# A change to a kernel

A Trainium2 kernel in raw Bass. Each change is traced through the code before it is run; then its result is given, and at the end why.

## The inputs

From the reference program:

~~~python
kernel_name = 'mk_early_fusion_d2_tok_img1024_r4_8a9f63'
~~~

The reference program's inputs, by name, type and shape:

~~~text
x: float32 [32, 3, 96, 96]
txt: float32 [32, 32, 256]
L0_tok_W: float32 [256, 768]
L0_tok_b: float32 [256]
L0_attn_Wq: float32 [256, 256]
L0_attn_bq: float32 [256]
L0_attn_Wk: float32 [256, 256]
L0_attn_bk: float32 [256]
L0_attn_Wv: float32 [256, 256]
L0_attn_bv: float32 [256]
L0_attn_Wo: float32 [256, 256]
L0_attn_bo: float32 [256]
L0_ffn_router_w: float32 [64, 256]
L0_ffn_e_bias: float32 [64]
L0_ffn_Wg: float32 [64, 256, 128]
L0_ffn_Wu: float32 [64, 256, 128]
L0_ffn_Wd: float32 [64, 128, 256]
L0_ffn_SWg: float32 [256, 256]
L0_ffn_SWu: float32 [256, 256]
L0_ffn_SWd: float32 [256, 256]
L1_attn_W_A: float32 [16, 256]
L1_attn_W_V: float32 [256, 256]
L1_attn_W_O: float32 [256, 256]
L1_attn_b_O: float32 [256]
L1_ffn_W1: float32 [8, 256, 1024]
L1_ffn_b1: float32 [8, 1024]
L1_ffn_W2: float32 [8, 1024, 256]
L1_ffn_b2: float32 [8, 256]
L1_ffn_Wr: float32 [256, 8]
L1_ffn_br: float32 [8]
~~~

## The kernel

This version passes the check below. Parts that the changes do not touch are left out, as marked.

~~~python
import concourse.bass as bass
from concourse import mybir
from contextlib import ExitStack
import numpy as np
P = 128
D = 256
DC = D // P
B = 32
NPATCH = 36
NTXT = 32
S = NPATCH + NTXT
T = B * S
# ... lines 13 to 28 left out
STRIPS, PER = P // STRIP, STRIP // HD
# ... lines 30 to 116 left out
def early_fusion(nc, a, out, upto=99):
    ctx = ExitStack()
    with ctx:
        k = {}
        def sb(name, shape, dt=fp32, stack=ctx):
            return stack.enter_context(nc.sbuf_tensor(name, shape, dt))
# ... lines 123 to 125 left out
        _, at = constants()
# ... lines 127 to 132 left out
        _, w2, b1, b2 = late_weights
        attn = dict(wq=w2[:, 0, 0:2, :], wk=w2[:, 0, 2:4, :], wv=w2[:, 0, 4:6, :], bq=b1[:, 0, 0:2], bk=b1[:, 0, 2:4],
# ... lines 135 to 137 left out
        k.update(out=out, stage_sems=[], h=h, xn=xn, xT=xT, cst=cst, sb=sb, logit1=logit1, late=late, attn=attn,
                 late_weights=late_weights, x_rows_1=x_rows_1, h_rows_1=h_rows_1)
# ... lines 140 to 161 left out
def embed_and_norm(nc, a, k):
# ... lines 163 to 167 left out
    with ExitStack() as st:
# ... lines 169 to 191 left out
        with nc.Block() as block:
            @block.sync
            def _(sp):
# ... lines 195 to 204 left out
                for name in ("wq", "wk", "wv"):
# ... lines 206 to 327 left out
def window_attention(nc, a, k, m, aT, wo):
# ... lines 329 to 337 left out
    with ExitStack() as st:
        sb = lambda n, s, d=fp32: k["sb"](f"wa_{n}", s, d, st)
        wq, wk, wv, bq, bk, bv = (k["attn"][n] for n in ("wq", "wk", "wv", "bq", "bk", "bv"))
# ... lines 341 to 358 left out
        pscore = st.enter_context(nc.psum_tensor("wa_scores", [P, STRIPS, 512], fp32))
        pturn = st.enter_context(nc.psum_tensor("wa_turn", [P, 512], fp32))
        pout = st.enter_context(nc.psum_tensor("wa_out", [P, 512], fp32))
        pjob = st.enter_context(nc.psum_tensor("wa_job", [P, 512], fp32))
        plast = st.enter_context(nc.psum_tensor("wa_last", [P, 512], fp32))
        pl_score = pscore[:, 0, P:P + S]
        pl_main, pl_tail = plast[:, 0:P], plast[0:ABLK * LAST, P:2 * P]
        pl_out, pl_sum = plast[:, 2 * P:3 * P], plast[:, 3 * P:3 * P + 16]
        (vals_set, tails_set, keys_spread, scored, masked, peaked, shifted, exped, summed, inverted, normalised, turned, turn_moved,
         weighted, placed, jobs_done, jobs_moved, l_spread, l_masked, l_peaked, l_negated, l_exped, l_inverted, l_rows, l_ready,
         l_turned, l_moved, l_weighted, l_picked, l_summed, l_placed) = sems(
            nc, k, "wa", "vals_set tails_set keys_spread scored masked peaked shifted exped summed inverted normalised turned turn_moved "
# ... lines 371 to 383 left out
        def pair_cols(unit, cols):
            first = unit // DC % (ABLK // 2) * 2
            return lambda x: x.rearrange("p (n t) -> p n t", t=S)[:, first:first + 2, cols]
        with nc.Block() as block:
            @block.sync
            def _(sp):
                sp.dma_start(wo[:, :, :], a["wo"]).then_inc(m["routing_in"], 16)
                sp.dma_start(m["router"][:, :, :], a["router"]).then_inc(m["routing_in"], 16)
                sp.dma_start(m["e_bias"][:, :], a["e_bias"].broadcast_to([P, E0])).then_inc(m["routing_in"], 16)
                sp.dma_start(m["up"][:, :, :], a["shared_up"]).then_inc(m["routing_in"], 16)
                sp.dma_start(m["down"][:, :, :], a["shared_down"]).then_inc(m["routing_in"], 16)
            @block.gpsimd
            def _(pool):
                nc.gpsimd.memset(vals[:, :, :, :, :], 0.0).then_inc(vals_set, 1)
                def spread(unit):
                    c = unit % DC
                    pool.wait_ge(jobs_moved, done_by(unit, f"k{c}"))
                    if unit >= 2:
                        pool.wait_ge(scored, unit - 1)
                    keys = pair_cols(unit, slice(0, HALF))(kT[:, unit // ABLK % 2, c, :])
                    for i in range(2):
                        ins = nc.gpsimd.tensor_tensor(
                            kheads[:, unit % 2, i, :, :], keys[:, i, :].unsqueeze(1).broadcast_to([P, PER, HALF]),
                            const("head_of").unsqueeze(2).broadcast_to([P, PER, HALF]), ALU.mult)
                    ins.then_inc(keys_spread, 1)
                def shift(unit):
                    pool.wait_ge(peaked, unit + 1)
                    nc.gpsimd.tensor_tensor(probs[:, unit % 4, :, :], probs[:, unit % 4, :, :],
                                            peak[:, unit % 2, :].unsqueeze(2).broadcast_to([P, HC, HALF]),
                                            ALU.subtract).then_inc(shifted, 1)
                def normalise(unit):
                    pool.wait_ge(inverted, unit + 1)
                    nc.gpsimd.tensor_tensor(probs[:, unit % 4, :, :], probs[:, unit % 4, :, :],
                                            inv[:, unit % 2, :].unsqueeze(2).broadcast_to([P, HC, HALF]),
                                            ALU.mult).then_inc(normalised, 1)
                def last_spread(pair):
                    unit = 2 * pair
                    pool.wait_ge(jobs_moved, done_by(unit, "q1"))
                    if pair >= 2:
                        pool.wait_ge(scored, 2 * (pair - 2) + 1)
                    for c in range(DC):
                        queries = pair_cols(unit, slice(HALF, S))(qT[:, unit // ABLK % 2, c, :])
                        ins = nc.gpsimd.tensor_tensor(
                            lq[:, pair % 2, c, :, :, :], queries.unsqueeze(2).broadcast_to([P, 2, HC, LAST]),
                            const("head8").unsqueeze(1).unsqueeze(3).broadcast_to([P, 2, HC, LAST]), ALU.mult)
                    ins.then_inc(l_spread, 1)
                def last_normalise(pair):
                    pool.wait_ge(l_inverted, pair + 1)
                    if pair:
                        pool.wait_ge(l_turned, pair)
                    nc.gpsimd.tensor_tensor(lrows[:, :], const("row_tail"), linv[:, 0:1].broadcast_to([P, 10]), ALU.mult)                        .then_inc(l_rows, 1)
                    pool.wait_ge(l_rows, pair + 1)
                    nc.gpsimd.tensor_tensor(ltail[:, :, :], lprob[:, pair % 2, HALF:S].unsqueeze(1).broadcast_to([P, ABLK, LAST]),
                                            lrows[:, pair % 2 * 4:pair % 2 * 4 + 4].unsqueeze(2)
                                            .broadcast_to([P, ABLK, LAST]), ALU.mult)
                    nc.gpsimd.tensor_tensor(lmain[:, :, :], lprob[:, pair % 2, 0:HALF].unsqueeze(1).broadcast_to([P, 2, HALF]),
                                            lrows[:, 8:10].unsqueeze(2).broadcast_to([P, 2, HALF]),
                                            ALU.mult).then_inc(l_ready, 1)
                spread(0)
                spread(1)
                last_spread(0)
                for step in range(STEPS + 1):
                    even = step % 2 == 0
                    if step < STEPS:
                        shift(step)
                    if step >= 1:
                        normalise(step - 1)
                    if even and 2 <= step <= STEPS:
                        last_normalise(step // 2 - 1)
                    if not even and (step + 1) // 2 < NPAIR:
                        last_spread((step + 1) // 2)
                    if step + 2 < STEPS:
                        spread(step + 2)
            @block.tensor
            def _(pe):
                def project(w, c, blk, into):
                    for kc in range(DC):
                        mm = nc.tensor.matmul(into[:, 0:CB], w[:, kc, c * P:(c + 1) * P], xT[:, kc, blk * CB:(blk + 1) * CB],
                                              start=(kc == 0), stop=(kc == DC - 1))
                    mm.then_inc(jobs_done, 1)
                def keep_running(n):
                    for _ in range(n):
                        nc.tensor.matmul(pjob[:, 0:D], wq[:, 0, 0:P], wq[:, 1, :], start=True, stop=True)
                def do_job(blk, kind):
                    pe.wait_ge(jobs_moved, job_at[blk, kind])
                    if kind[0] in "qk":
                        project(wq if kind[0] == "q" else wk, int(kind[1]), blk, pjob)
                        return
                    if kind == "vt":
                        pe.wait_ge(tails_set, 1)
                        for kc in range(DC):
                            mm = nc.tensor.matmul(pjob[0:ABLK * LAST, 0:D], tails[:, kc, blk * ABLK:(blk + 1) * ABLK, :]
                                                  .rearrange("p n t -> p (n t)"), wv[:, kc, :],
                                                  start=(kc == 0), stop=(kc == DC - 1))
                        mm.then_inc(jobs_done, 1)
                        return
                    for n in range(2):
                        first = blk * CB + (2 * int(kind[1]) + n) * S
                        for kc in range(DC):
                            for odd in range(2):
                                mm = nc.tensor.matmul(pjob[odd * HALF:(odd + 1) * HALF, n * P:(n + 1) * P],
                                                      xT[:, kc, first:first + HALF], wv[:, kc, odd * P:(odd + 1) * P],
                                                      start=(kc == 0), stop=(kc == DC - 1))
                    mm.then_inc(jobs_done, 1)
                def score(unit):
                    c, slot = unit % DC, unit // ABLK % 2
                    pe.wait_ge(keys_spread, unit + 1)
                    pe.wait_ge(jobs_moved, done_by(unit, f"q{c}"))
                    if unit:
                        pe.wait_ge(masked, unit)
                        pe.wait_ge(l_masked, (unit + 1) // 2)
                    queries = pair_cols(unit, slice(0, HALF))(qT[:, slot, c, :])
                    for i in range(2):
                        for g in range(STRIPS):
                            strip = slice(g * STRIP, (g + 1) * STRIP)
                            mm = nc.tensor.matmul(pscore[i * HALF:(i + 1) * HALF, g, 0:P], queries[strip, i, :],
                                                  kheads[strip, unit % 2, i, :, :].rearrange("p m n -> p (m n)"),
                                                  start=True, stop=True)
                    if c == 0:
                        pair = unit // 2
                        pe.wait_ge(l_spread, pair + 1)
                        pe.wait_ge(jobs_moved, done_by(unit, "k1"))
                        for i in range(2):
                            for cc in range(DC):
                                keys = pair_cols(unit, slice(0, S))(kT[:, slot, cc, :])
                                at = (i * DC + cc) * LROWS
                                mm = nc.tensor.matmul(pl_score[at:at + LROWS, :],
                                                      lq[:, pair % 2, cc, i, :, :].rearrange("p h q -> p (h q)"), keys[:, i, :],
                                                      start=True, stop=True)
                    mm.then_inc(scored, 1)
                def turn(unit):
                    pe.wait_ge(normalised, unit + 1)
                    if unit:
                        pe.wait_ge(turn_moved, unit)
                    for two in range(HC // 2):
                        mm = nc.tensor.transpose(pturn[:, two * P:(two + 1) * P],
                                                 probs[:, unit % 4, 2 * two:2 * two + 2, :].rearrange("p h n -> p (h n)"), ident)
                    mm.then_inc(turned, 1)
                def weigh(unit):
                    c, slot, pair = unit % DC, unit // ABLK % 2, unit // DC % (ABLK // 2)
                    pe.wait_ge(turn_moved, unit + 1)
                    pe.wait_ge(jobs_moved, done_by(unit, f"v{pair}"))
                    if unit:
                        pe.wait_ge(placed, unit)
                    for i in range(2):
                        for two in range(HC // 2):
                            mm = nc.tensor.matmul(pout[two * STRIP:(two + 1) * STRIP, i * HALF:(i + 1) * HALF],
                                                  vals[:, slot, 2 * pair + i, c * (HC // 2) + two, :],
                                                  probsT[:, unit % 2, two, i, :], start=True, stop=True)
                    mm.then_inc(weighted, 1)
                def last_turn(pair):
                    pe.wait_ge(l_ready, pair + 1)
                    if pair:
                        pe.wait_ge(l_placed, pair)
                    nc.tensor.transpose(pl_main, lmain[:, :, :].rearrange("p o n -> p (o n)"), ident)
                    nc.tensor.transpose(pl_tail, ltail[:, :, :].rearrange("p n q -> p (n q)"), ident).then_inc(l_turned, 1)
                def last_weigh(pair):
                    slot, first = pair // 2 % 2, pair % 2 * 2
                    pe.wait_ge(l_moved, pair + 1)
                    pe.wait_ge(jobs_moved, done_by(2 * pair, "vt"))
                    for i in range(2):
                        for c in range(DC):
                            at = (i * DC + c) * LROWS
                            nc.tensor.matmul(pl_out[at:at + LROWS, :], lmainT[:, at:at + LROWS],
                                             vals[:, slot, first + i, c * (HC // 2):(c + 1) * (HC // 2), :]
                                             .rearrange("p t n -> p (t n)"), start=True, stop=False)
                            mm = nc.tensor.matmul(pl_out[at:at + LROWS, :], ltailT[:, at:at + LROWS],
                                                  vtail[:, slot, c * P:(c + 1) * P], start=False, stop=True)
                    mm.then_inc(l_weighted, 1)
                def last_sum(pair):
                    pe.wait_ge(l_picked, pair + 1)
                    nc.tensor.matmul(pl_sum, lout[:, :, :].rearrange("p h n -> p (h n)"), const("row_sel"),
                                     start=True, stop=True).then_inc(l_summed, 1)
                pe.wait_ge(w_in, 96)
                for (blk, kind), into in zip(FIRST, (pout, pjob, pturn, plast)):
                    project(wq if kind[0] == "q" else wk, int(kind[1]), blk, into)
                for step in range(STEPS + 3):
                    jobs = jobs_of(step)
                    if step < STEPS:
                        score(step)
                    if step >= 3:
                        weigh(step - 3)
                    if step >= 3 and step % 2 == 1:
                        last_weigh((step - 3) // 2)
                    for job in jobs[:1]:
                        do_job(*job)
                    if step >= STEPS:
                        keep_running(3)
                    if 0 <= step - 2 < STEPS:
                        turn(step - 2)
                    for job in jobs[1:]:
                        do_job(*job)
                    if 2 <= step < STEPS + 2 and step % 2 == 0:
                        last_turn(step // 2 - 1)
                    if step >= 3 and step % 2 == 1:
                        last_sum((step - 3) // 2)
                keep_running(3)
            @block.vector
            def _(dve):
                def mask(unit):
                    dve.wait_ge(scored, unit + 1)
                    if unit >= 4:
                        dve.wait_ge(turned, unit - 3)
                    nc.vector.tensor_tensor(probs[:, unit % 4, :, :].rearrange("p (g m) n -> p g m n", m=PER),
                                            pscore[:, :, 0:P].rearrange("p g (m n) -> p g m n", n=HALF),
                                            const("mask").unsqueeze(1).unsqueeze(1).broadcast_to([P, STRIPS, PER, HALF]),
                                            ALU.add).then_inc(masked, 1)
                def find_peak(unit):
                    dve.wait_ge(masked, unit + 1)
                    if unit >= 2:
                        dve.wait_ge(shifted, unit - 1)
                    nc.vector.tensor_reduce(peak[:, unit % 2, :], probs[:, unit % 4, :, :], AX.X, ALU.max).then_inc(peaked, 1)
                def add_up(unit):
                    dve.wait_ge(exped, unit + 1)
                    if unit:
                        dve.wait_ge(inverted, unit)
                    nc.vector.tensor_reduce(total[:, :], probs[:, unit % 4, :, :], AX.X, ALU.add).then_inc(summed, 1)
                def invert(unit):
                    dve.wait_ge(summed, unit + 1)
                    if unit >= 2:
                        dve.wait_ge(normalised, unit - 1)
                    nc.vector.reciprocal(inv[:, unit % 2, :], total[:, :]).then_inc(inverted, 1)
                def last_mask(pair):
                    if pair >= 2:
                        dve.wait_ge(l_ready, pair - 1)
                    nc.vector.tensor_tensor(lprob[:, pair % 2, :], pl_score, const("last_mask"), ALU.add).then_inc(l_masked, 1)
                def last_peak(pair):
                    dve.wait_ge(l_masked, pair + 1)
                    if pair:
                        dve.wait_ge(l_negated, pair)
                    nc.vector.tensor_reduce(lpeak[:, :], lprob[:, pair % 2, :], AX.X, ALU.max).then_inc(l_peaked, 1)
                def last_invert(pair):
                    dve.wait_ge(l_exped, pair + 1)
                    if pair:
                        dve.wait_ge(l_ready, pair)
                    nc.vector.reciprocal(linv[:, :], lsum[:, pair % 2:pair % 2 + 1]).then_inc(l_inverted, 1)
                def last_pick(pair):
                    dve.wait_ge(l_weighted, pair + 1)
                    if pair:
                        dve.wait_ge(l_summed, pair)
                    nc.vector.tensor_tensor(lout[:, :, :], pl_out.rearrange("p (h n) -> p h n", n=HD),
                                            const("row_head").unsqueeze(2).broadcast_to([P, HC, HD]), ALU.mult)\
                        .then_inc(l_picked, 1)
                nc.vector.tensor_copy(tails[:, :, :, :], xT[:, :, :].rearrange("p c (n t) -> p c n t", t=S)[:, :, :, HALF:S])                    .then_inc(tails_set, 1)
                for step in range(STEPS + 3):
                    even = step % 2 == 0
                    if step < STEPS:
                        mask(step)
                        if even:
                            last_mask(step // 2)
                        find_peak(step)
                        if even:
                            last_peak(step // 2)
                    if 1 <= step <= STEPS:
                        add_up(step - 1)
                        invert(step - 1)
                    if even and 2 <= step <= STEPS:
                        last_invert(step // 2 - 1)
                    if not even and step >= 3:
                        last_pick((step - 3) // 2)
            @block.scalar
            def _(act):
                scale = float(HD) ** -0.5
                def move_job(blk, kind, src=pjob):
                    slot = blk % 2
                    act.wait_ge(jobs_done, job_at[blk, kind] + 1)
                    if kind[0] in "qk":
                        c = int(kind[1])
                        dst, bias = (qT, bq) if kind[0] == "q" else (kT, bk)
                        nc.scalar.activation(dst[:, slot, c, :], src[:, 0:CB], ACT.Identity, bias=bias[:, c:c + 1])\
                            .then_inc(jobs_moved, 1)
                        return
                    if kind == "vt":
# ... lines 657 to 674 left out
                def move_turned(unit):
# ... lines 676 to 678 left out
                    nc.scalar.activation(probsT[:, unit % 2, :, :, :].rearrange("p t i n -> p (t i n)"), pturn[:, :], ACT.Copy)\
# ... lines 680 to 709 left out
                for (blk, kind), src in zip(FIRST, (pout, pjob, pturn, plast)):
# ... lines 711 to 903 left out
def join_and_route(nc, k, m, r, aT, wo):
# ... lines 905 to 911 left out
    with ExitStack() as rs:
# ... lines 913 to 932 left out
        pup = rs.enter_context(nc.psum_tensor("m0_pup", [P, 2, 512], fp32))
        pdown = rs.enter_context(nc.psum_tensor("m0_pdown", [P, 2, 512], fp32))
        pcount = rs.enter_context(nc.psum_tensor("m0_pcount", [P, 3, 512], fp32))
        ptable = rs.enter_context(nc.psum_tensor("m0_ptable", [P, 512], fp32))
        pproj, pturn = pup, pdown
# ... lines 938 to 944 left out
        with nc.Block() as block:
# ... lines 946 to 977 left out
            def _(act):
# ... lines 979 to 983 left out
                for n, (lo, hi) in enumerate(BATCHES):
                    act.wait_ge(measured, hi)
                    nc.scalar.activation(std[:, lo:hi], mv[:, lo:hi, 1], ACT.Sqrt, bias=eps[:, 0:1]).then_inc(rooted, 1)
                    for t in range(lo, hi):
                        act.wait_ge(turned, t + 1)
                        nc.scalar.activation(xT[:, :, t * P:(t + 1) * P],
                                             pturn[:, t % 2, 0:D].rearrange("p (c n) -> p c n", c=DC),
# ... lines 991 to 1009 left out
            def _(pe):
# ... lines 1011 to 1017 left out
                def turn(t):
# ... lines 1019 to 1021 left out
                    for c in range(DC):
                        mm = nc.tensor.transpose(pturn[:, t % 2, c * P:(c + 1) * P], xn[:, t, c * P:(c + 1) * P], ident)
# ... lines 1024 to 1218 left out
def expert_tiles_0(nc, a, k, ids, tile_expert_row, x_rows, y_rows, r, coef, wt):
# ... lines 1220 to 1235 left out
    with ExitStack() as es:
# ... lines 1237 to 1246 left out
        pturn = es.enter_context(nc.psum_tensor("x0_pturn", [P, 3, 512], fp32))
        pup = es.enter_context(nc.psum_tensor("x0_pup", [P, 3, 512], fp32))
        pdown = es.enter_context(nc.psum_tensor("x0_pdown", [P, 2, 512], fp32))
# ... lines 1250 to 1254 left out
        with nc.Block() as block:
# ... lines 1256 to 1306 left out
            def _(pe):
                def turn(n, s, bank):
                    pe.wait_ge(x_in[s], (n + 1) * 16)
                    for c in range(DC):
                        mm = nc.tensor.transpose(pturn[:, bank, c * P:(c + 1) * P], x[:, s, c * P:(c + 1) * P], ident)
# ... lines 1312 to 1364 left out
            def _(act):
                def move_turned(j, s, bank):
                    act.wait_ge(turned, j + 1)
                    nc.scalar.activation(xt[:, s, :], pturn[:, bank, 0:D], ACT.Copy).then_inc(turn_moved, 1)
# ... lines 1369 to 1451 left out
def roll_layer(nc, a, k, r, wt, y_rows, shared_up, shared_down):
# ... lines 1453 to 1491 left out
    with ExitStack() as st:
# ... lines 1493 to 1527 left out
        w1, w2, _, _ = k["late_weights"]
        with nc.Block() as block:
# ... lines 1530 to 1564 left out
            def _(pe):
# ... lines 1566 to 1635 left out
                def fill(g, n):
                    if 0 < g <= NG:
                        pe.wait_ge(zf_moved, g)
                    for _ in range(n):
                        nc.tensor.matmul(pz[:, 0:FILL], r["before_b"][:, :], filler[:, 0:FILL], start=True, stop=True)
# ... lines 1641 to 1647 left out
                def fill_mid(g, n):
                    if steady(g):
                        return
                    if not 0 <= g < NG:
                        return fill(g, n)
# ... lines 1653 to 1690 left out
                for i in range(STEPS):
# ... lines 1692 to 1697 left out
                    if has1:
                        fill(g1, WAITING.get(g1, 6))
# ... lines 1700 to 1704 left out
                    for t in ins[1:]:
                        if not steady(g1):
                            fill(g1, 2)
# ... lines 1708 to 1711 left out
                    if has1:
                        if not steady(g1):
                            fill(g1, 2)
                        mix_logits(g1)
                        values(g1, 0)
                    if has2 and not has1:
                        fill(g2 + 1, 6)
                        for p in halves(g2):
                            invert(g2, p)
                            fill(g2 + 1, 3)
                        project(g2)
                        for t in outs:
                            turn("out", t)
                            fill(g2 + 1, 2)
                        for t in outs:
                            choose(t, g1)
                        fill(g2 + 1, 10)
# ... lines 1729 to 2111 left out
def expert_tiles_1(nc, a, k, r, ids, ids_out, tile_expert_row, x_rows, w1, w2, guessed_in, gate_out):
# ... lines 2113 to 2125 left out
    with ExitStack() as es:
# ... lines 2127 to 2133 left out
        pturn = es.enter_context(nc.psum_tensor("x1_pturn", [P, R, 512], fp32))
        pup = es.enter_context(nc.psum_tensor("x1_pup", [P, R, FC1 // HB, 512], fp32))
        pdown = es.enter_context(nc.psum_tensor("x1_pdown", [P, R, 512], fp32))
# ... lines 2137 to 2143 left out
        with nc.Block() as block:
# ... lines 2145 to 2215 left out
            def _(pe):
                def turn(j):
# ... lines 2218 to 2221 left out
                    for c in range(DC):
                        mm = nc.tensor.transpose(pturn[:, s, c * P:(c + 1) * P], x[:, s, c * P:(c + 1) * P], ident)
# ... lines 2224 to 2267 left out
            def _(act):
                for j in range(SLOTS1):
# ... lines 2270 to 2274 left out
                    nc.scalar.activation(xt[:, s, :], pturn[:, s, 0:D], ACT.Copy).then_inc(turn_moved, 1)
# ... lines 2276 to 2302 left out
_INPUTS = ["patches", "txt", "tok_w", "tok_b", "wq", "wk", "wv", "wo", "bq", "bk", "bv", "bo",
           "router", "e_bias", "experts0", "shared_up", "shared_down",
           "w_a", "w_v", "w_o", "b_o", "w1", "b1", "w2", "b2", "wr", "br", "consts"]
def layout(np, x, txt, L0_tok_W, L0_tok_b, L0_attn_Wq, L0_attn_bq, L0_attn_Wk, L0_attn_bk, L0_attn_Wv, L0_attn_bv,
# ... lines 2307 to 2319 left out
    return {
# ... lines 2321 to 2323 left out
        "wq": rows(L0_attn_Wq), "wk": rows(L0_attn_Wk), "wv": rows(np.asarray(L0_attn_Wv)[:, by_parity]), "wo": rows(L0_attn_Wo),
# ... lines 2325 to 2351 left out
~~~

## The check

Each version is built for the chip and then run in the instruction-level simulator with its race detector on. The run must end, and the outputs must be finite and agree with the reference within bounds. A version can fail by a data race, a semaphore race, a deadlock, NaN or inf, wrong values, a read of memory that it has not written, or a refusal by the build. The simulator fills memory that was never written with NaN and refuses most reads of bytes that still belong to an earlier tile. The race detector takes semaphore waits and drains, with what follows from them, as order. Queue order serves between TensorE's matmuls and transposes, except in the row-tile case below; on another engine it does not order a compute instruction's write after an earlier compute instruction's read, whatever the distance. It also counts as data races, when nothing orders them, two engines on one PSUM bank and 32-partition quadrant, reads included; two matmuls from different row tiles of one tiling mode into one bank and quadrant; and two Pool instructions in which different Q7 cores both read or both write the same 16 partitions, the cores being counted from each operand's start partition. A wait on an engine's compute instruction covers its earlier compute instructions. Most reads of SBUF or PSUM bytes last written under another tensor's name are refused, padding included.

## Change 1, to the kernel above

~~~diff
--- before.py
+++ after.py
@@ -464,6 +464,9 @@
                 def keep_running(n):
                     for _ in range(n):
                         nc.tensor.matmul(pjob[:, 0:D], wq[:, 0, 0:P], wq[:, 1, :], start=True, stop=True)
+                def fill(n):
+                    for _ in range(n):
+                        nc.tensor.matmul(plast[:, 3 * P + 16:512], wq[:, 0, 0:P], wq[:, 1, 0:P - 16], start=True, stop=True)
                 def do_job(blk, kind):
                     pe.wait_ge(jobs_moved, job_at[blk, kind])
                     if kind[0] in "qk":
@@ -559,6 +562,7 @@
                     project(wq if kind[0] == "q" else wk, int(kind[1]), blk, into)
                 for step in range(STEPS + 3):
                     jobs = jobs_of(step)
+                    fill(1)
                     if step < STEPS:
                         score(step)
                     if step >= 3:
@@ -569,8 +573,10 @@
                         do_job(*job)
                     if step >= STEPS:
                         keep_running(3)
+                    fill(1)
                     if 0 <= step - 2 < STEPS:
                         turn(step - 2)
+                    fill(1)
                     for job in jobs[1:]:
                         do_job(*job)
                     if 2 <= step < STEPS + 2 and step % 2 == 0:
~~~

### Trace

1. The hunks, in order.
 - Hunk 1 defines `fill(n)`: a matmul into `plast[:, 3 * P + 16:512]`, stationary `wq[:, 0, 0:P]`, moving `wq[:, 1, 0:P - 16]`, `start=True, stop=True`, no semaphore.
 - Hunk 2 calls `fill(1)` at the top of every step, before `score(step)`.
 - Hunk 3 calls `fill(1)` before `turn(step - 2)` and again before `jobs[1:]`.
 - No wait, increment, pool or tensor is added.

2. Shape and legality of the new matmul. The output columns are 400 to 511, which is 112. The moving operand has `P - 16` = 112 columns, and K = M = 128. `plast` is `[P, 512]` fp32, exactly 2 KiB, so the output stays in one bank. The operand `wq` was loaded before `pe.wait_ge(w_in, 96)`, and every fill follows that wait. The build has no ground to refuse it.

3. Do the columns overlap live data? `pl_main` is 0:128, `pl_tail` 128:256, `pl_out` 256:384, `pl_sum` 384:400. Columns 400:512 belong to nobody, and nothing reads them. No value is overwritten.

4. Does `start=True` break an accumulation? The Trainium skill's PSUM page says that such a matmul clears the written bits of the whole bank in the quadrants it writes, here all four. The groups that accumulate in `plast` are `project(..., plast)` and the pair in `last_weigh` (`start=True, stop=False`, then `start=False, stop=True`). Each is issued with no fill between its members, and TensorE matmuls complete in program order. Cleared bits therefore hurt no sum, and wrong values do not arise this way.

5. Do other engines touch the bank of `plast` while a fill may run? The same page says that two engines on one bank and quadrant collide whatever the addresses, so the spare columns give no protection. The check counts this as a data race. Each fill therefore needs order against every ScalarE and VectorE access to `plast`.

6. Step 0. TensorE issues `project` for the `zip(FIRST, (pout, pjob, pturn, plast))` jobs, each ending in `mm.then_inc(jobs_done, 1)`. The next instruction is the step 0 `fill(1)`, with no wait in front. ScalarE runs the matching `zip(FIRST, ...)` loop, and `move_job` reads `src[:, 0:CB]` after `act.wait_ge(jobs_done, job_at[blk, kind] + 1)`. That loop's body and the length of `FIRST` are left out. If `FIRST` has four jobs, the read of `plast` waits for the project but nothing makes the fill wait for the read: `score(0)` waits on `jobs_moved` only after the fill.

7. A trip whose TensorE and VectorE loop lines are all printed: step 3. `last_weigh(0)` writes `pl_out` and raises `l_weighted` to 1. VectorE's `last_pick(0)` passes `dve.wait_ge(l_weighted, pair + 1)` and reads `pl_out`, partitions 0 to 127, columns 256:384. TensorE goes on to `jobs[:1]`, whose wait is on `jobs_moved`, raised by ScalarE and not by this VectorE read. It then issues `fill(1)`, which writes the same bank on all four quadrants. The wait that covers the read is `pe.wait_ge(l_picked, pair + 1)` in `last_sum(0)`, at the end of the step, after both later fills.

8. Could `turn(1)` order it? `turn(1)` stands after the first of those fills, and its wait `normalised >= 2` is a Pool count. The fill in front of it has no such wait at all. The pair is unordered.

9. The step 2 to step 3 boundary. `last_turn(0)` closes step 2 with `l_turned`. The step 3 top fill follows at once, while the moves of `pl_main` and `pl_tail` raise `l_moved`, first awaited in `last_weigh(0)` after that fill. The lines of that move are left out, but the wait comes too late for the fill.

10. Step `STEPS + 1`, the last odd one, has the same order as step 3: `last_weigh`, then two fills, then `last_sum`. The existing `keep_running` writes `pjob`, a different bank, and only once `step >= STEPS`, so it does not enter this question. The fills carry no waits or increments, so no semaphore race or deadlock is added.

11. Weighing. Memory contents, shapes and accumulation all hold. The certain fault is TensorE writing the bank of `plast` with no order against ScalarE and VectorE reads of it, possibly from step 0 and in any case at step 3 against `last_pick(0)`. Nothing precedes it. The forecast is a data race through a PSUM bank conflict.

Verdict before the run: it fails with a data race (chance of passing: 3 in 100).

### Result

The version failed with a data race.

~~~text
PsumBankConflict: PSUM bank conflict (core 0): Activation READ(wa_last) and the earlier PE WRITE(wa_last) both use PSUM bank 7, partitions 0-31, and nothing orders them: the earlier instruction is PE instruction #139 and engine Activation is only synchronized with PE instructions through #138.
Prior Instruction I-948 :  PE Matmult out=[dt.float32@wa_last_set+400:[[512, 128], [1, 112]]] in=[dt.float32@late_w2_set+256:[[4096, 128], [1, 112]], dt.float32@late_w2_set:[[4096, 128], [1, 128]]] start_tensor_calc=True stop_tensor_calc=True tile_size=(128, 128) tile_position=(0, 0) 
Current Instruction I-3159 : ACT Activation wait:S[wa_jobs_done]>=4 out=[dt.float32@wa_qT_set+272:[[1088, 128], [1, 272]]] in=[dt.float32@wa_last_set:[[512, 128], [1, 272]], dt.float32@late_b1_set+1:[[16, 128], [1, 1]], 1, 0] func=ActivationFunctionType.Identity  update:S[wa_jobs_moved]++1
~~~

## Trying a fix

Step 6 found it: PE #139 is the step 0 `fill(1)` (`wa_last` +400, 112 columns); the Activation waits `wa_jobs_done` >= 4, covered by PE #138, and reads `wa_last` columns 0:272 in bank 7. Later fills need bank ownership too, so `masked` and `l_masked` guard bank 0 of `pscore`.

~~~diff
--- before.py
+++ after.py
@@ -465,7 +465,10 @@
                     for _ in range(n):
                         nc.tensor.matmul(pjob[:, 0:D], wq[:, 0, 0:P], wq[:, 1, :], start=True, stop=True)
-                def fill(n):
-                    for _ in range(n):
-                        nc.tensor.matmul(plast[:, 3 * P + 16:512], wq[:, 0, 0:P], wq[:, 1, 0:P - 16], start=True, stop=True)
+                def fill(scores):
+                    scores = min(scores, STEPS)
+                    if scores:
+                        pe.wait_ge(masked, scores)
+                        pe.wait_ge(l_masked, (scores + 1) // 2)
+                    nc.tensor.matmul(pscore[:, 0, 3 * P + 16:512], wq[:, 0, 0:P], wq[:, 1, 0:P - 16], start=True, stop=True)
                 def do_job(blk, kind):
                     pe.wait_ge(jobs_moved, job_at[blk, kind])
@@ -563,5 +566,5 @@
                 for step in range(STEPS + 3):
                     jobs = jobs_of(step)
-                    fill(1)
+                    fill(step)
                     if step < STEPS:
                         score(step)
@@ -574,8 +577,8 @@
                     if step >= STEPS:
                         keep_running(3)
-                    fill(1)
+                    fill(step + 1)
                     if 0 <= step - 2 < STEPS:
                         turn(step - 2)
-                    fill(1)
+                    fill(step + 1)
                     for job in jobs[1:]:
                         do_job(*job)
~~~

Only `mask` and `last_mask` read the `pscore` banks, and each fill now waits for every such read of the scores issued so far; columns 400:512 hold no score. The next read waits for a later `scored`. The new risk is a deadlock, but `mask(step)` needs only `turned` up to `step - 3` and earlier last-row work, all issued before. Full-array fills beside strip matmuls in bank 0 have a precedent in `pl_score`. The left-out ScalarE order leaves slight doubt. Chance of passing: 86 in 100.

The patched version passed the check.

The run confirms that no fill conflicts in bank 0 of `pscore` and that the added waits do not deadlock; nothing ran on a chip. The patch cures the fault and keeps all three fillers. It gives up overlap: `turn(step - 2)` and `jobs[1:]` now also wait for the current masks. "`mask(step)` needs only `turned` up to `step - 3`" is false: it also needs `scored`, and its queue stands behind waits such as `exped`. The precedent in `pl_score` is not a full-array one: those matmuls use all 128 rows, but each writes only the `LROWS` partitions of one of four blocks.

## Why change 1 failed

The rule is from the Trainium skill's PSUM page: two engines may not touch one bank and quadrant at once, whatever the columns. Before the change, TensorE's later writes to `plast` stood behind waits for the reads: `l_moved` in `last_weigh`, `l_picked` in `last_sum`, `l_placed` in `last_turn`. The read that the message names raises `jobs_moved`, which TensorE awaits in `score` and `do_job` before its next write to `plast`, in `last_turn(0)`; the counts awaited are in left-out lines. The page says that the hardware raises `PSUM_COLLISION` and that colliding reads mostly return wrong data, so a chip would be harmed whenever the two overlap (not run).

The trace in hindsight. The forecast was right. Steps 5 and 6 decide the case, and both hold. Step 6 made the pair conditional, "If `FIRST` has four jobs", because that list and the loop body are left out; the message settles that ScalarE reads `plast` there. Steps 7 and 8 name a second fault, the fill against `last_pick(0)` at step 3. The report stops before it, so it is not run, but the printed lines support it. Step 9 rests partly on left-out move lines. The patched version has neither conflict, since no filler writes `plast`.

To carry over. When a filler matmul is put into spare columns of a PSUM bank, check that semaphore waits put it before or after every other engine's access to that bank and quadrant, read or write, because disjoint columns give no protection.
